# A change to a kernel

A Trainium2 kernel in raw Bass. Each change is traced through the code before it is run; then its result is given, and at the end why.

## The inputs

From the reference program:

~~~python
kernel_name = 'mk_xattn_ffn_d1_seqx_r4_aff8f9'
~~~

The reference program's inputs, by name, type and shape:

~~~text
x: float32 [4, 512, 512]
ctx_1024: float32 [4, 512, 256]
fside_BxSx2_0: float32 [4, 512, 2]
L0_xattn_Wq: float32 [512, 512]
L0_xattn_Wkv: float32 [256, 1024]
L0_xattn_Wout: float32 [512, 512]
L0_xattn_bout: float32 [512]
L0_ffn_w_fc: float32 [2048, 512]
L0_ffn_w_proj: float32 [512, 2048]
~~~

## The kernel

This version passes the check below. Parts that the changes do not touch are left out, as marked.

~~~python
import math
from contextlib import ExitStack
import concourse.bass as bass
from concourse import mybir
F32 = mybir.dt.float32
F32R = mybir.dt.float32r
BF16 = mybir.dt.bfloat16
F16 = mybir.dt.float16
ACT = mybir.ActivationFunctionType
ALU = mybir.AluOpType
AX = mybir.AxisListType
P = 128
BATCH, SEQ, DIM, CTX = 4, 512, 512, 256
HEADS, HEAD = 32, 16
FFN = 4 * DIM
TILES = BATCH * SEQ // P
CHUNKS = SEQ // P
KX, KC = DIM // P, CTX // P
GH = 4
HG = HEADS // GH
GROUPS = BATCH * HG
PAIRS = GROUPS // 2
GW = GH * HEAD
PARTS = 3
STACK = 6 * HEAD
# ... lines 26 to 28 left out
Q_B = 128.0
# ... lines 30 to 35 left out
STACK_SLOTS = 4
STACK_LOADS = DMA * 7
INPUT_SLOTS = 4
QUARTERS = FFN // DIM
O_SLOTS = 2
HALF = FFN // 2
# ... lines 42 to 46 left out
class Region:
    def __init__(self, tensor):
        self.tensor, self.used = tensor, 0
    def take(self, words, dt=F32):
        flat = self.tensor[:, self.used:self.used + words]
        self.used += words
        return flat if dt == F32 else flat.bitcast(dt)
class Memory:
    def __init__(self, nc, stack):
# ... lines 56 to 59 left out
        self.ternary_words = sb("ternary_words", [P, GROUPS * DIM // 2], F32)
# ... lines 61 to 63 left out
        self.wT = self.ternary_words[:].bitcast(F16).rearrange("p (n d) -> p n d", d=DIM)
# ... lines 65 to 68 left out
        self.gammas = sb("gammas", [P, 2], F32)
# ... lines 70 to 73 left out
        with ExitStack() as early:
            rounded = lambda name, n, width: [early.enter_context(nc.sbuf_tensor(f"{name}_{part}", [P, n, width], F32R))[:]
                                              for part in ("high", "low")]
            self.wq_sb, self.wk_sb, self.wv_sb = (
                rounded(name, n, DIM) for name, n in (("wq", KX), ("wk", KC), ("wv", KC)))
            self.xT, self.ctxT = rounded("xT", 2, DIM), rounded("ctxT", 2, CTX)
        self.late_words = sb("late_words", [P, 22 * DIM], F32)
        self.banks = stack.enter_context(nc.psum_tensor("banks", [P, 8, SEQ], F32))
# ... lines 82 to 86 left out
class Project:
    def __init__(self, nc, mem, sem):
        self.nc, self.mem = nc, mem
        low, high = Region(mem.probs_words), Region(mem.attn_words)
        blocks = lambda words, n: words.rearrange("p (k d) -> p k d", k=n)
        self.wq_raw = blocks(low.take(KX * DIM), KX)
        self.wk_raw = blocks(low.take(KC * DIM), KC)
        self.wv_raw = blocks(low.take(KC * DIM), KC)
        self.ffn_piece = low.take(8 * DIM).rearrange("p (i w d) -> p i w d", i=INPUT_SLOTS, w=2)
        self.ffn_abs = blocks(high.take(2 * DIM), 2)
        self.x_sb = blocks(high.take(INPUT_SLOTS * DIM), INPUT_SLOTS)
        self.straight, self.crossed, self.rotated, self.rest = [
            [high.take(DIM) for s in range(2)] for i in range(4)]
        self.ctx_sb = blocks(high.take(INPUT_SLOTS * CTX), INPUT_SLOTS)
        tables = Region(mem.ternary_words)
        self.parts = tables.take(2 * 2 * PARTS * KX * P, BF16).rearrange(
            "p (i s t k r) -> p i s t k r", i=2, s=2, t=PARTS, k=KX)
        self.xn = blocks(tables.take(2 * DIM), 2)
        self.whole, self.over, self.shifted, self.sine, self.neg_sine = [tables.take(TILES * ANGLES) for i in range(5)]
        self.cosine = tables.take(2 * TILES * ANGLES)
# ... lines 107 to 119 left out
        banks = mem.banks
# ... lines 121 to 123 left out
        self.total_bank = banks[:, 7, 0:2]
# ... lines 125 to 137 left out
        self.ctx_low_ready = sem("ctx_low_ready")
# ... lines 139 to 142 left out
        self.total_ready = sem("total_ready")
        self.gamma_step = sem("gamma_step")
# ... lines 145 to 157 left out
        self.ctxT_saved = sem("ctxT_saved")
        self.v_projected = sem("v_projected")
        self.v_saved = sem("v_saved")
        self.projected = [sem(f"{s}_projected") for s in "kq"]
        self.multiplied = [sem(f"{s}_multiplied") for s in "kq"]
        self.summed = [sem(f"{s}_summed") for s in "kq"]
        self.turned = [sem(f"{s}_turned") for s in "kq"]
        self.first_done = [sem(f"{s}_first_done") for s in "kq"]
        self.rest_done = [sem(f"{s}_rest_done") for s in "kq"]
# ... lines 167 to 179 left out
    def load_first(self, sp, x, ctx, pos, wq, wkv):
# ... lines 181 to 183 left out
        sp.dma_start(self.wk_raw, wkv_rows[:, :, 0:DIM]).then_inc(self.w_loaded["wk"], DMA)
        self.load_x(sp, x, 0)
        sp.dma_start(self.wv_raw, wkv_rows[:, :, DIM:2 * DIM]).then_inc(self.w_loaded["wv"], DMA)
# ... lines 187 to 194 left out
    def load_piece(self, sp, w_fc, w_proj, n):
# ... lines 196 to 199 left out
        sp.dma_start(self.ffn_piece[:, i, 1], w_proj.rearrange("(o p) d -> o p d", p=P)[n // 4, :, i * DIM:(i + 1) * DIM]
                     ).then_inc(self.piece_loaded[i], DMA)
    def store_parts(self, sp, n):
# ... lines 203 to 205 left out
        done = [self.first_done, self.second_done, self.third_done]
        for s, part in ((0, 0), (0, 1), (1, 0), (0, 2), (1, 1), (1, 2)):
            sp.wait_ge(done[part][s], n + 1)
# ... lines 209 to 216 left out
    def turn_ctx(self, pe, n):
        pe.wait_ge(self.ctx_loaded[n % INPUT_SLOTS], (n // INPUT_SLOTS + 1) * DMA)
        need(pe, self.ctx_low_ready, n)
# ... lines 220 to 223 left out
    def turn_x(self, pe, n):
        pe.wait_ge(self.xn_ready, n + 1)
        need(pe, self.x_low_ready, n)
        for k in range(KX):
# ... lines 228 to 237 stand in the diff
                    pe.wait_ge(*high[k])
                if low and b == 1:
                    pe.wait_ge(*low[k])
                mm = self.nc.tensor.matmul(out, lhs[a][:, slot, k * P:(k + 1) * P], rhs[b][:, k, :],
                                           start=(a + b + k == 0), stop=(a == 1 and k == count - 1))
        mm.then_inc(done, 1)
    def project_k(self, pe, n):
        first = lambda ready: [(ready, 1)] * KC if n == 0 else None
        pe.wait_ge(self.ctxT_saved, n + 1)
        need(pe, self.multiplied[0], n)
        self.product(pe, self.in_bank[0], self.ctxT, n % 2, self.wk_sb, (self.ctx_low_ready, n + 1), self.projected[0],
                     first(self.w_high_ready), first(self.w_low_ready))
    def project_v(self, pe, n):
        first = lambda ready: [(ready, 2)] * KC if n == 0 else None
# ... lines 252 to 264 stand in the diff
        for k in range(KX):
            mm = self.nc.tensor.transpose(self.turned_bank[s][:, k * P:(k + 1) * P],
                                          self.rotated[s][:, k * P:(k + 1) * P], self.mem.ident[:])
        mm.then_inc(self.turned[s], 1)
    def add_totals(self, pe):
        pe.wait_ge(self.abs_summed, 1)
        pe.wait_ge(self.ones_ready, 1)
        self.nc.tensor.matmul(self.total_bank, self.ones[:], self.abs_sum[:], start=True, stop=True
                              ).then_inc(self.total_ready, 1)
    def sum_ffn(self, dve):
        dve.wait_ge(self.piece_summed, 2 * TILES)
        dve.tensor_reduce(self.abs_sum[:], self.abs_sums[:], AX.X, ALU.add).then_inc(self.abs_summed, 1)
    def weigh_ffn(self, dve):
        mem = self.mem
        dve.wait_ge(self.total_ready, 1)
        dve.tensor_scalar(mem.gammas[:], self.total_bank, 1.0 / (FFN * DIM), None, ALU.mult).then_inc(self.gamma_step, 1)
        dve.wait_ge(self.gamma_step, 1)
        dve.tensor_scalar(self.gamma_eps[:], mem.gammas[:], FFN_EPS, None, ALU.add).then_inc(self.gamma_step, 1)
        dve.wait_ge(self.gamma_step, 2)
        dve.tensor_scalar(mem.limits[:, 0], self.gamma_eps[:], 0.5, None, ALU.mult).then_inc(self.gamma_step, 1)
        dve.tensor_scalar(mem.limits[:, 1], self.gamma_eps[:], -0.5, None, ALU.mult).then_inc(self.gamma_step, 1)
    def make_tables(self, dve):
        flat = self.angle[:].rearrange("p t a f -> p (t a f)")
        done = [0]
        def then(ins, more=1):
            done[0] += more
            ins.then_inc(self.tables_step, 1)
        def settled():
            dve.wait_ge(self.tables_step, done[0])
        def reduce(values):
            then(dve.tensor_scalar(self.whole, values, 1 / (2 * math.pi), ROUNDER, ALU.mult, ALU.add))
# ... lines 296 to 298 left out
            then(dve.scalar_tensor_tensor(self.whole, self.over, -TWO_PI_HIGH, values, ALU.mult, ALU.add))
            settled()
            then(dve.scalar_tensor_tensor(values, self.over, -TWO_PI_LOW, self.whole, ALU.mult, ALU.add))
# ... lines 302 to 305 left out
        for f in range(FREQS):
            then(dve.tensor_scalar(self.angle[:, :, :, f].rearrange("p t a -> p a t"), self.pos_bank,
                                   10000.0 ** (-f / FREQS), None, ALU.mult))
# ... lines 309 to 317 left out
    def negate_sine(self, dve):
        dve.wait_ge(self.sines_ready, 2)
        dve.tensor_scalar(self.neg_sine, self.sine, -1.0, None, ALU.mult).then_inc(self.tables_ready, 1)
# ... lines 321 to 328 left out
    def rope_products(self, dve, n, s):
# ... lines 330 to 333 left out
        dve.wait_ge(self.projected[s], n + 1)
        need(dve, self.summed[s], n)
        dve.tensor_tensor(view(self.straight[s]), view(self.in_bank[s]), table(self.cosine, HEAD), ALU.mult)
        dve.tensor_tensor(pairs(self.crossed[s], 0), pairs(self.in_bank[s], 1), table(self.neg_sine, ANGLES), ALU.mult)
        dve.tensor_tensor(pairs(self.crossed[s], 1), pairs(self.in_bank[s], 0), table(self.sine, ANGLES), ALU.mult
                          ).then_inc(self.multiplied[s], 1)
    def take_first(self, dve, n, s):
        dve.wait_ge(self.turned[s], n + 1)
# ... lines 342 to 344 left out
        dve.tensor_tensor(self.rest[s].rearrange("p (k c) -> p k c", k=KX),
                          self.turned_bank[s].rearrange("p (k c) -> p k c", k=KX),
                          self.part_now(n, s, 0), ALU.subtract).then_inc(self.rest_done[s], 1)
    def weight_low(self, dve, ready, low, raw, high):
        dve.wait_ge(*ready)
        dve.tensor_tensor(low, raw, high.bitcast(F32), ALU.subtract).then_inc(self.w_low_ready, 1)
    def ctx_low(self, dve, n):
        r = n % 2
        dve.wait_ge(self.ctxT_saved, n + 1)
        need(dve, self.v_projected, n - 1)
        dve.tensor_tensor(self.ctxT[1][:, r], self.ctxT_bank, self.ctxT[0][:, r].bitcast(F32), ALU.subtract
                          ).then_inc(self.ctx_low_ready, 1)
    def x_low(self, dve, n):
        r = n % 2
        dve.wait_ge(self.xT_saved, n + 1)
        need(dve, self.projected[1], n - 1)
        dve.tensor_tensor(self.xT[1][:, r], self.xT_bank, self.xT[0][:, r].bitcast(F32), ALU.subtract
                          ).then_inc(self.x_low_ready, 1)
    def save_ctx(self, act, n):
# ... lines 364 to 366 left out
        act.copy(self.ctxT[0][:, r], self.ctxT_bank).then_inc(self.ctxT_saved, 1)
    def save_x(self, act, n):
        r = n % 2
        act.wait_ge(self.x_turned, n + 1)
        need(act, self.projected[1], n - 1)
        act.copy(self.xT[0][:, r], self.xT_bank).then_inc(self.xT_saved, 1)
    def weight_high(self, act, loaded, high, raw, ready):
        act.wait_ge(loaded, DMA)
        act.copy(high, raw).then_inc(ready, 1)
# ... lines 376 to 387 left out
    def save_v(self, act, n):
        act.wait_ge(self.v_projected, n + 1)
        out = self.mem.v_all.rearrange("p (b g) c e -> p b c g e", b=BATCH)[:, n // CHUNKS, n % CHUNKS]
        act.copy(out, self.v_bank.rearrange("p (g e) -> p g e", g=HG)).then_inc(self.v_saved, 1)
    def first_part(self, act, n, s):
        need(act, self.parts_stored[n % 4 // 2], n // 4 * PAIR_STORES)
        act.wait_ge(self.turned[s], n + 1)
        act.copy(self.part_now(n, s, 0), self.turned_bank[s].rearrange("p (k c) -> p k c", k=KX)
                 ).then_inc(self.first_done[s], 1)
    def second_part(self, act, n, s):
        act.wait_ge(self.rest_done[s], n + 1)
# ... lines 399 to 405 left out
    def weight_high_too(self, pool, loaded, high, raw, ready):
        pool.wait_ge(loaded, DMA)
        pool.tensor_copy(high, raw).then_inc(ready, 1)
    def spread(self, pool, n):
# ... lines 410 to 418 left out
        pool.tensor_scalar(self.rstd[:, r, 2:3], self.moments[:, r, 0:1], self.rstd[:, r, 1:2], -1.0, ALU.mult, ALU.mult
                           ).then_inc(self.rstd_ready, 1)
    def sum_products(self, pool, n, s):
        pool.wait_ge(self.multiplied[s], n + 1)
        need(pool, self.turned[s], n)
        pool.tensor_tensor(self.rotated[s], self.straight[s], self.crossed[s], ALU.add).then_inc(self.summed[s], 1)
    def last_part(self, pool, n, s):
        pool.wait_ge(self.second_done[s], n + 1)
        pool.tensor_tensor(self.part_now(n, s, 2), self.rest[s].rearrange("p (k c) -> p k c", k=KX),
                           self.part_now(n, s, 1), ALU.subtract).then_inc(self.third_done[s], 1)
class Attend:
# ... lines 430 to 435 stand in the diff
    def __init__(self, nc, mem, prj, sem):
        self.nc, self.mem, self.prj = nc, mem, prj
        sb, banks = mem.sb, mem.banks
        self.probs = mem.probs_words[:].rearrange("p (c h q) -> p c h q", c=CHUNKS, h=GH)
        self.attnT = mem.attn_words[:].rearrange("p (i q) -> p i q", q=SEQ)
        late = Region(mem.late_words)
        slots = lambda words, n: words.rearrange("p (s q) -> p s q", s=n)
# ... lines 443 to 450 stand in the diff
        self.sums = sb("sums", [P, 2, SUMS], F32)
        self.maxima = sb("maxima", [P, 2, GH * CHUNKS], F32)
        self.neg_max = sb("neg_max", [P, 2, GH * CHUNKS], F32)
        self.max_parts = sb("max_parts", [P, 2, 2 * GH * CHUNKS], BF16)
# ... lines 455 to 479 left out
        self.split_ready = sem("split_ready")
        self.max_turned = sem("max_turned")
# ... lines 482 to 485 left out
        self.o_saved = sem("o_saved")
        self.cut = sem("cut")
        self.ternary_ready = sem("ternary_ready")
        self.inverted = sem("inverted")
# ... lines 490 to 495 stand in the diff
            sp.wait_ge(self.prj.parts_stored[pair], PAIR_STORES * (g // HG + 1))
        need(sp, self.st_ready, (g - STACK_SLOTS + 1) * 16)
        for stack_sb, where, runs in (
            (mem.q_stack, mem.q_parts, ((0, 0, 3), (3, 0, 2), (5, 0, 1))),
            (mem.k_stack, mem.k_parts, ((0, 1, 1), (1, 0, 1), (2, 0, 1), (3, 0, 3))),
        ):
            src = where[g].rearrange("t (d h) c -> (t d) (h c)", h=GH)
            for to, part, count in runs:
                sp.dma_start(stack_sb[to * HEAD:(to + count) * HEAD, slot].rearrange("p h c -> p (h c)"),
                             src[part * HEAD:(part + count) * HEAD]).then_inc(self.stacks_loaded[slot], DMA)
# ... lines 506 to 509 left out
    def load_weight(self, sp, w_fc, w_proj, n):
        half = n % 4 // 2
        need(sp, self.ternary_ready, n - 1)
        if n % 2 == 0:
            sp.dma_start(self.raw[:, 0], w_fc.rearrange("(i h p) d -> h i p d", h=2, p=P)[half, n // 4]
                         ).then_inc(self.raw_loaded[0], DMA)
        else:
            sp.dma_start(self.raw[:, 1].rearrange("p (r c) -> p r c", r=2),
# ... lines 518 to 526 left out
    def load_sums(self, sp, pair):
# ... lines 528 to 531 left out
        heads = self.mem.o_rows[2 * pair:2 * pair + 2].rearrange("g (j t d) q -> t d (g j) q", t=2, d=HEAD)
# ... lines 533 to 538 left out
    def load_quotients(self, sp, pair):
# ... lines 540 to 542 left out
        rows = self.mem.o_rows[2 * pair:2 * pair + 2].rearrange("g (j t d) q -> t (g j) d q", t=2, d=HEAD)
        sp.dma_start(self.numer[:, r], rows[0]).then_inc(self.inverse_loaded[r], DMA)
        sp.dma_start(self.inverse[:, r], self.mem.inverse_rows[pair].unsqueeze(1).to_broadcast([2 * GH, HEAD, SEQ])
# ... lines 546 to 555 left out
    def scores(self, pe, g, j):
        head, slot = j // 2, g % STACK_SLOTS
        if j == 0:
            pe.wait_ge(self.stacks_loaded[slot], (g // STACK_SLOTS + 1) * STACK_LOADS)
        if g == self.EARLY and j == 0:
            pe.wait_ge(self.max_saved, 1)
        if g == self.EARLY and j == 1:
            pe.wait_ge(self.prj.v_saved, TILES)
            pe.wait_ge(self.prj.multiplied[0], TILES)
        need(pe, self.scores_read, (g - self.EARLY) * 2 * GH + j - 1)
        for i in range(2):
            c = j % 2 * 2 + i
            mm = self.nc.tensor.matmul(self.score_slot[j % 2][:, i],
                                       self.mem.q_stack[0:STACK, slot, head, c * P:(c + 1) * P],
                                       self.mem.k_stack[0:STACK, slot, head, :], start=True, stop=True)
        mm.then_inc(self.scores_ready, 1)
    def early_scores(self, pe, i):
        g, head, c = i // (GH * CHUNKS), i // CHUNKS % GH, i % CHUNKS
        if i % (GH * CHUNKS) == 0:
            pe.wait_ge(self.stacks_loaded[g], STACK_LOADS)
        need(pe, self.early_read, i)
        self.nc.tensor.matmul(self.early_bank, self.mem.q_stack[0:STACK, g, head, c * P:(c + 1) * P],
                              self.mem.k_stack[0:STACK, g, head, :], start=True, stop=True).then_inc(self.early_ready, 1)
    def turn_first_max(self, pe):
        pe.wait_ge(self.split_ready, 1)
        self.nc.tensor.transpose(self.early_max_bank, self.max_parts[:, 0], self.mem.identb[:]).then_inc(self.max_turned, 1)
    def turn_max(self, pe, g):
        pe.wait_ge(self.split_ready, g + 1)
        if g > 0:
            pe.wait_ge(self.exp_done, (g - 1) * 16 + self.before_turn + 1)
        self.nc.tensor.transpose(self.max_bank, self.max_parts[:, g % 2], self.mem.identb[:]
                                 ).then_inc(self.max_turned, 1)
    def scores_turned(self, pe, g, k):
        c, head, slot = k // GH, k % GH, g % STACK_SLOTS
        if k == 0:
            if g == 0:
# ... lines 592 to 600 stand in the diff
            pe.wait_ge(self.max_saved, g + 2)
        else:
            pe.wait_ge(self.exp_done, g * 16 + self.before_turn + 1)
        self.nc.tensor.matmul(self.mem.banks[:, self.ST_BANK[k]],
                              self.mem.k_stack[0:STACK + 2, slot, head, c * P:(c + 1) * P],
                              self.mem.q_stack[0:STACK + 2, slot, head, :], start=True, stop=True
                              ).then_inc(self.st_ready, 1)
    def weigh_v(self, pe, g, c):
# ... lines 609 to 614 stand in the diff
            need(pe, self.o_saved, g)
        for j in range(GH):
# ... lines 617 to 630 stand in the diff
            if c > 0 and 0 <= turned < GROUPS:
                self.weigh_v(pe, turned, c - 1)
# ... lines 633 to 639 stand in the diff
    def early_maxima(self, dve, i):
        g, at = i // (GH * CHUNKS), i % (GH * CHUNKS)
        dve.wait_ge(self.early_ready, i + 1)
        dve.tensor_reduce(self.maxima[:, g, at:at + 1], self.early_bank, AX.X, ALU.max).then_inc(self.early_read, 1)
    def row_maxima(self, dve, g, j):
        dve.wait_ge(self.scores_ready, (g - self.EARLY) * 2 * GH + j + 1)
        if j == 0:
            need(dve, self.split_ready, g - 1)
        dve.tensor_reduce(self.maxima[:, g % 2, 2 * j:2 * j + 2], self.score_slot[j % 2], AX.X, ALU.max
                          ).then_inc(self.scores_read, 1)
# ... lines 650 to 657 left out
    def exponentials(self, act, g, k):
        c, head = k // GH, k % GH
        act.wait_ge(self.st_ready, g * 16 + k + 1)
        if head == 0:
            need(act, self.pv_done, (g - 1) * CHUNKS + c + 1)
        act.activation(self.probs[:, c, head, :], self.mem.banks[:, self.ST_BANK[k]], ACT.Exp,
                       scale=1 / math.sqrt(HEAD)).then_inc(self.exp_done, 1)
    def save_max(self, act, g):
        act.wait_ge(self.max_turned, g + 1)
        if g >= 2:
            act.wait_ge(self.max_loaded[(g - 2) % STACK_SLOTS], ((g - 2) // STACK_SLOTS + 1) * DMA)
        act.copy(self.max_rows[:, g % 2], self.max_bank if g else self.early_max_bank).then_inc(self.max_saved, 1)
    def split_maxima(self, pool, g):
        r, half = g % 2, GH * CHUNKS
        if g < self.EARLY:
            pool.wait_ge(self.early_read, (g + 1) * GH * CHUNKS)
        else:
            pool.wait_ge(self.scores_read, (g + 1 - self.EARLY) * 2 * GH)
        pool.tensor_scalar(self.neg_max[:, r], self.maxima[:, r], -1.0, None, ALU.mult).then_inc(self.neg_ready, 1)
        need(pool, self.max_turned, g - 1)
        pool.wait_ge(self.neg_ready, g + 1)
        pool.tensor_scalar(self.max_parts[:, r, 0:half], self.neg_max[:, r], 1.0, None, ALU.mult
                           ).then_inc(self.high_ready, 1)
        pool.wait_ge(self.high_ready, g + 1)
        pool.tensor_tensor(self.max_parts[:, r, half:2 * half], self.neg_max[:, r], self.max_parts[:, r, 0:half],
                           ALU.subtract).then_inc(self.split_ready, 1)
    def ternarise(self, pool, n):
        w, limits = n % 2, self.mem.limits
        if n == 0:
            pool.wait_ge(self.prj.gamma_step, 4)
        pool.wait_ge(self.raw_loaded[w], (n // 2 + 1) * DMA)
        need(pool, self.ternary_ready, n)
        pool.tensor_scalar(self.below[:], self.raw[:, w], limits[:, 1, w:w + 1], None, ALU.is_lt).then_inc(self.cut, 1)
        need(pool, self.wT_turned[w], n // 2 * DMA)
        pool.tensor_scalar(self.ternary[:, w], self.raw[:, w], limits[:, 0, w:w + 1], None, ALU.is_gt
                           ).then_inc(self.cut, 1)
# ... lines 694 to 699 stand in the diff
                         self.mem.v_all[:, g].rearrange("p c (h d) -> p c h d", h=GH)).then_inc(self.v_staged, 1)
    def divide(self, pool, pair):
        pool.wait_ge(self.inverse_loaded[pair % 2], (pair // 2 + 1) * 2 * DMA)
        pool.tensor_tensor(self.attnT[:, pair], self.numer[:, pair % 2], self.inverse[:, pair % 2], ALU.mult
                           ).then_inc(self.divided, 1)
class Rows:
    def __init__(self, nc, mem, att, sem):
        self.nc, self.mem, self.att = nc, mem, att
        sb, late, banks = mem.sb, att.late, mem.banks
        blocks = lambda words, n: words.rearrange("p (k d) -> p k d", k=n)
        self.x1 = [late.take(DIM) for i in range(X1_SLOTS - 1)]
        self.u_parts = late.take(2 * DIM, F16).rearrange("p (s t c) -> p s t c", s=2, t=2)
        self.uT = late.take(U_SLOTS * DIM, F16).rearrange("p (s i r) -> p s i r", s=U_SLOTS, r=P)
        values = Region(mem.v_words)
        self.wout_sb = blocks(values.take(KX * DIM), KX)
        self.bout_sb = values.take(DIM)
        self.x_in = blocks(values.take(2 * DIM), 2)
        self.centred = blocks(values.take(2 * DIM), 2)
        self.u = values.take(DIM)
        self.y = blocks(values.take(2 * DIM), 2)
        self.x1.append(values.take(DIM))
        self.half_max = values.take(2)
        self.h = mem.probs_words[:].rearrange("p (s c) -> p s c", s=H_SLOTS)
        stacks = Region(mem.stack_words)
        self.h_parts = stacks.take(2 * FFN, F16).rearrange("p (s t c) -> p s t c", s=2, t=2)
        self.hT = stacks.take(2 * FFN, F16).rearrange("p (s t k r) -> p s t k r", s=2, t=2, r=P)
# ... lines 726 to 732 left out
        self.gamma_128 = sb("gamma_128", [P, 2], F32)
# ... lines 734 to 743 left out
        self.h_turned = [[sem(f"h_turned_{slot}_{part}") for part in range(2)] for slot in range(2)]
# ... lines 745 to 776 left out
        self.gamma_set = sem("rows_gamma_set")
    def load_bias(self, sp, bout):
        sp.wait_ge(self.att.v_staged, 3 * HG)
        sp.dma_start(self.bout_sb, bout.rearrange("(a d) -> a d", a=1).to_broadcast([P, DIM])
# ... lines 781 to 801 left out
    def turn_last(self, sp, part, half):
        n, k = TILES - 1, FFN // P // 2
        r, done = n % 2, self.h_first if part == 0 else self.parts_ready
        sp.wait_ge(done, n + 1 + half)
# ... lines 806 to 813 left out
    def mix(self, pe, n):
        att = self.att
        pe.wait_ge(att.divided, (n // CHUNKS + 1) * KX)
        if n == 0:
            pe.wait_ge(self.wout_loaded, KX * DMA)
            pe.wait_ge(att.scores_read, (GROUPS - att.EARLY) * 2 * GH)
# ... lines 820 to 838 left out
    def contract(self, pe, n):
# ... lines 840 to 843 left out
        for part in range(2):
            if n < TILES - 1:
                pe.wait_ge(self.h_turned[r][part], (n // 2 + 1) * DMA)
            for k in range(FFN // P):
                if n == TILES - 1 and k % (HALF // P) == 0:
                    pe.wait_ge(self.last_turned[part][k // (HALF // P)], DMA)
                mm = self.nc.tensor.matmul(self.proj_bank[r], self.hT[:, r, part, k], self.projT[:, k // 2, k % 2],
                                           start=(k + part == 0), stop=(part == 1 and k == FFN // P - 1))
# ... lines 852 to 867 left out
    def quantise_u(self, dve, n):
# ... lines 869 to 876 left out
        dve.tensor_scalar(now(2), now(1), -Q_B, None, ALU.mult).then_inc(self.u_step, 1)
        dve.wait_ge(self.u_spread_ready, n + 1)
        dve.scalar_tensor_tensor(now(3), now(1), 0.0, self.u_powers[:, r, 1:2], ALU.mult, ALU.add
# ... lines 880 to 882 left out
        dve.tensor_scalar(self.u, self.centred[:, r], now(2), Q_B, ALU.mult, ALU.min).then_inc(self.u_clipped, 1)
        need(dve, self.fc_ready, (n - U_SLOTS + 1) * QUARTERS)
        need(dve, self.h_ready, (n - U_SLOTS + 1) * QUARTERS)
        dve.scalar_tensor_tensor(self.row_scale[:, n % U_SLOTS], now(0), now(3), self.gamma_128[:, 0:1],
                                 ALU.mult, ALU.mult).then_inc(self.scale_ready, 1)
# ... lines 888 to 890 left out
        dve.tensor_scalar(self.u_parts[:, r, 0], self.u, -Q_B, None, ALU.max).then_inc(self.u_first, 1)
        dve.wait_ge(self.u_first, n + 1)
        dve.scalar_tensor_tensor(self.u_parts[:, r, 1], self.u, -Q_B, self.u_parts[:, r, 0], ALU.max, ALU.subtract
                                 ).then_inc(self.u_ready, 1)
    def statistics(self, dve, n):
        for o in range(QUARTERS):
# ... lines 897 to 899 left out
            dve.bn_stats(self.h_stats[:, o], self.h[:, n % H_SLOTS, o * DIM:(o + 1) * DIM]
# ... lines 901 to 906 left out
    def clip_h(self, dve, n):
# ... lines 908 to 915 left out
        dve.tensor_scalar(scale(2), scale(1), -Q_B, None, ALU.mult).then_inc(self.h_step, 1)
        dve.wait_ge(self.h_spread_ready, n + 1)
        dve.scalar_tensor_tensor(scale(3), scale(1), 0.0, self.h_powers[:, r, 1:2], ALU.mult, ALU.add
                                 ).then_inc(self.h_step, 1)
        dve.wait_ge(self.h_step, n * 5 + 4)
        dve.tensor_scalar(now, now, scale(2), Q_B, ALU.mult, ALU.min).then_inc(self.h_step, 1)
        need(dve, self.y_ready, n - 3)
        dve.scalar_tensor_tensor(self.out_scale[:, n % 4], scale(0), scale(3), self.gamma_128[:, 1:2],
                                 ALU.mult, ALU.mult).then_inc(self.out_scale_ready, 1)
        need(dve, self.h_turned[r][0], n // 2 * DMA)
        dve.wait_ge(self.h_step, n * 5 + 5)
        dve.tensor_scalar(self.h_parts[:, r, 0], now, -Q_B, None, ALU.max).then_inc(self.h_first, 1)
    def second_h(self, dve, n):
# ... lines 929 to 931 left out
        dve.scalar_tensor_tensor(self.h_parts[:, r, 1], now, -Q_B, self.h_parts[:, r, 0], ALU.max, ALU.subtract
# ... lines 933 to 935 left out
    def clip_last(self, dve):
# ... lines 937 to 949 left out
        dve.tensor_scalar(scale(2), scale(1), -Q_B, None, ALU.mult).then_inc(self.h_step, 1)
        dve.wait_ge(self.h_step, n * 5 + 3)
        need(dve, self.h_turned[r][0], n // 2 * DMA)
        for half in range(2):
            dve.tensor_scalar(halves[half], halves[half], scale(2), Q_B, ALU.mult, ALU.min).then_inc(self.last_clipped, 1)
            dve.wait_ge(self.last_clipped, 1 + half)
            dve.tensor_scalar(self.h_parts[:, r, 0, half * HALF:(half + 1) * HALF], halves[half], -Q_B, None, ALU.max
                              ).then_inc(self.h_first, 1)
    def split_last(self, dve):
# ... lines 959 to 962 left out
        for half in range(2):
            part = self.h_parts[:, r, :, half * HALF:(half + 1) * HALF]
            dve.wait_ge(self.h_first, n + 1 + half)
            dve.scalar_tensor_tensor(part[:, 1], halves[half], -Q_B, part[:, 0], ALU.max, ALU.subtract
                                     ).then_inc(self.parts_ready, 1)
        dve.wait_ge(self.h_spread_ready, n + 1)
        dve.scalar_tensor_tensor(scale(3), scale(1), 0.0, self.h_powers[:, r, 1:2], ALU.mult, ALU.add
# ... lines 970 to 972 left out
        dve.scalar_tensor_tensor(self.out_scale[:, n % 4], scale(0), scale(3), self.gamma_128[:, 1:2],
                                 ALU.mult, ALU.mult).then_inc(self.out_scale_ready, 1)
    def finish(self, dve, n):
# ... lines 976 to 978 left out
        dve.scalar_tensor_tensor(self.y[:, n % 2], self.proj_bank[n % 2], self.out_scale[:, n % 4],
                                 self.x1[n % X1_SLOTS], ALU.mult, ALU.add).then_inc(self.y_ready, 1)
# ... lines 981 to 985 left out
    def activate(self, act, n, o):
# ... lines 987 to 990 left out
        act.activation(self.h[:, n % H_SLOTS, o * DIM:(o + 1) * DIM], self.fc_bank[o], ACT.Gelu,
# ... lines 992 to 1000 left out
    def spread_u(self, pool, n):
# ... lines 1002 to 1004 left out
        pool.tensor_scalar(self.u_powers[:, r, 0:1], self.u_moments[:, r, 1:2], 1.0 + FFN_EPS, LN_EPS * FFN_EPS,
                           ALU.mult, ALU.add).then_inc(self.u_eps_added, 1)
# ... lines 1007 to 1018 left out
def xattn_ffn(nc, x, ctx, pos, wq, wkv, wout, bout, w_fc, w_proj, out):
    with ExitStack() as stack:
        def sem(name):
            return stack.enter_context(nc.semaphore(name))
# ... lines 1023 to 1028 stand in the diff
        block = stack.enter_context(nc.Block())
        @block.sync
        def _(sp):
            prj.load_first(sp, x, ctx, pos, wq, wkv)
            prj.set_rows(sp, att.rows_set)
            prj.load_ctx(sp, ctx, 2)
            prj.load_x(sp, x, 2)
            for s in range(TILES + 6):
# ... lines 1037 to 1041 left out
                if s == TILES + 4:
                    sp.wait_ge(prj.projected[1], TILES)
                    att.load_weight(sp, w_fc, w_proj, 0)
                    att.load_weight(sp, w_fc, w_proj, 1)
                if within(s - 5, TILES) and (s - 5) % 2 == 1:
# ... lines 1047 to 1053 stand in the diff
            for s in range(GROUPS + 3):
                if 2 <= s < GROUPS:
                    att.load_weight(sp, w_fc, w_proj, s)
                if STACK_SLOTS <= s < GROUPS:
                    att.load_stacks(sp, s)
# ... lines 1059 to 1092 left out
        def _(pe):
            pe.wait_ge(filled, 4)
            prj.turn_positions(pe)
            prj.turn_ctx(pe, 0)
            prj.project_k(pe, 0)
            prj.turn_x(pe, 0)
# ... lines 1099 to 1104 stand in the diff
                    prj.turn_x(pe, s - 2)
                if within(s - 4, TILES):
# ... lines 1107 to 1131 stand in the diff
                att.tensor_step(pe, s)
                if s >= GROUPS:
                    rows.mix(pe, s - GROUPS)
            for s in range(TILES + 2):
                if s < TILES:
# ... lines 1137 to 1143 left out
        def _(dve):
            plain = lambda t: t.rearrange("p k (g d h) -> p (k g) d h", h=GH, d=HEAD)
            order = lambda t: t.rearrange("p k (g h d) -> p (k g) d h", h=GH, d=HEAD)
# ... lines 1147 to 1154 left out
            prj.negate_sine(dve)
            dve.wait_ge(prj.tables_ready, 1)
            prj.rope_products(dve, 0, 0)
            for k in range(KX):
                prj.weight_low(dve, (prj.wq_high_ready[k % 2], k // 2 + 1), plain(one(prj.wq_sb[1], k)),
# ... lines 1160 to 1198 stand in the diff
                        att.invert_sums(dve, (s - 7) // 2)
                    att.row_maxima(dve, s, j)
            att.save_sums(dve, GROUPS - 3)
            dve.wait_ge(rows.gamma_set, 1)
            rows.add_residual(dve, 0)
# ... lines 1204 to 1233 left out
        def _(act):
            plain = lambda t: t.rearrange("p k (g d h) -> p (k g) d h", h=GH, d=HEAD)
            order = lambda t: t.rearrange("p k (g h d) -> p (k g) d h", h=GH, d=HEAD)
# ... lines 1237 to 1243 left out
            for k in (0, 2):
                prj.weight_high(act, prj.wq_loaded[k], plain(one(prj.wq_sb[0], k)), order(one(prj.wq_raw, k)),
                                prj.wq_high_ready[0])
            prj.save_v(act, 0)
            prj.save_ctx(act, 1)
            prj.normalise(act, 1)
            for s in range(3, TILES + 4):
                if 2 <= s - 2 < TILES:
                    prj.save_ctx(act, s - 2)
                if within(s - 2, TILES):
                    prj.save_x(act, s - 2)
                if within(s - 4, TILES):
# ... lines 1256 to 1261 stand in the diff
                    prj.sum_pieces(act, s - 3)
                if 1 <= s - 3 < TILES:
# ... lines 1264 to 1274 stand in the diff
                        att.save_max(act, s - 1)
                    if k == 3 and s == GROUPS + 1:
                        rows.centre_u(act, 0)
            rows.centre_u(act, 1)
# ... lines 1279 to 1290 left out
        def _(pool):
# ... lines 1292 to 1299 left out
            for s in range(TILES + 4):
# ... lines 1301 to 1307 left out
                if s == 1:
                    plain = lambda t, k: t[:, k:k + 1].rearrange("p k (g d h) -> p (k g) d h", h=GH, d=HEAD)
                    order = lambda t, k: t[:, k:k + 1].rearrange("p k (g h d) -> p (k g) d h", h=GH, d=HEAD)
                    for k in (1, 3):
                        prj.weight_high_too(pool, prj.wq_loaded[k], plain(prj.wq_sb[0], k), order(prj.wq_raw, k),
                                            prj.wq_high_ready[1])
                if s == 3:
# ... lines 1315 to 1330 stand in the diff
                if s < GROUPS:
                    att.ternarise(pool, s)
                if 2 <= s < GROUPS:
                    att.split_maxima(pool, s)
# ... lines 1335 to 1355 left out
_OUTS = [((BATCH, SEQ, DIM), "float32")]
# ... lines 1357 to 1374 left out
~~~

## The check

Each version is built for the chip and then run in the instruction-level simulator with its race detector on. The run must end, and the outputs must be finite and agree with the reference within bounds. A version can fail by a data race, a semaphore race, a deadlock, NaN or inf, wrong values, a read of memory that it has not written, or a refusal by the build. The simulator fills memory that was never written with NaN and refuses most reads of bytes that still belong to an earlier tile. The race detector takes semaphore waits and drains, with what follows from them, as order. Queue order serves between TensorE's matmuls and transposes, except in the row-tile case below; on another engine it does not order a compute instruction's write after an earlier compute instruction's read, whatever the distance. It also counts as data races, when nothing orders them, two engines on one PSUM bank and 32-partition quadrant, reads included; two matmuls from different row tiles of one tiling mode into one bank and quadrant; and two Pool instructions in which different Q7 cores both read or both write the same 16 partitions, the cores being counted from each operand's start partition. A wait on an engine's compute instruction covers its earlier compute instructions. Most reads of SBUF or PSUM bytes last written under another tensor's name are refused, padding included.

## Change 1, to the kernel above

~~~diff
--- before.py
+++ after.py
@@ -228,10 +228,12 @@
             mm = self.nc.tensor.transpose(self.xT_bank[:, k * P:(k + 1) * P], self.xn[:, n % 2, k * P:(k + 1) * P],
                                           self.mem.ident[:])
         mm.then_inc(self.x_turned, 1)
-    def product(self, pe, out, lhs, slot, rhs, low_ready, done, high=None, low=None):
+    def product(self, pe, out, lhs, slot, rhs, low_ready, done, high=None, low=None, between=None):
         count = rhs[0].shape[1]
         for a, b in ((0, 0), (0, 1), (1, 0)):
             if a == 1:
+                if between is not None:
+                    self.att.early_scores(pe, between)
                 pe.wait_ge(*low_ready)
             for k in range(count):
                 if high and a + b == 0:
@@ -252,13 +254,13 @@
         need(pe, self.v_saved, n)
         self.product(pe, self.v_bank, self.ctxT, n % 2, self.wv_sb, (self.ctx_low_ready, n + 1), self.v_projected,
                      first(self.w_high_ready), first(self.w_low_ready))
-    def project_q(self, pe, n):
+    def project_q(self, pe, n, between=None):
         high = [(self.wq_high_ready[k % 2], k // 2 + 1) for k in range(KX)] if n == 0 else None
         low = [(self.w_low_ready, 3 + k) for k in range(KX)] if n == 0 else None
         pe.wait_ge(self.xT_saved, n + 1)
         need(pe, self.multiplied[1], n)
         self.product(pe, self.in_bank[1], self.xT, n % 2, self.wq_sb, (self.x_low_ready, n + 1), self.projected[1],
-                     high, low)
+                     high, low, between)
     def turn_rotated(self, pe, n, s):
         pe.wait_ge(self.summed[s], n + 1)
         need(pe, self.rest_done[s], n)
@@ -430,6 +432,8 @@
     HALFWAY = 8
     EARLY = 2
     SINGLES = EARLY * GH * CHUNKS
+    FIRST_STEP = 10
+    PER_STEP = (3, 3, 3, 4, 4, 4, 4, 4, 3)
     RING = [4 + i % 3 for i in range(15)] + [5, 6]
     TURN_BANK = RING[HALFWAY]
     ST_BANK = RING[:HALFWAY] + RING[HALFWAY + 1:]
@@ -443,8 +447,8 @@
         self.o_ring = slots(late.take(O_SLOTS * SEQ), O_SLOTS)
         self.numer = slots(late.take(2 * SEQ), 2)
         self.inverse = slots(late.take(2 * SEQ), 2)
+        self.raw = slots(late.take(2 * DIM), 2)
         self.v_ones = late.take(2 * CHUNKS * GH * 2 * HEAD).rearrange("p (s c h e) -> p s c h e", s=2, c=CHUNKS, h=GH)
-        self.raw = slots(late.take(2 * DIM), 2)
         self.below = late.take(DIM // 2, F16)
         self.ternary = slots(late.take(DIM, F16), 2)
         self.late = late
@@ -490,6 +494,12 @@
         self.pads_ready = sem("pads_ready")
         self.v_staged = sem("v_staged")
         self.divided = sem("divided")
+    def early_of(self, s):
+        at = s - self.FIRST_STEP
+        if not 0 <= at < len(self.PER_STEP):
+            return []
+        first = sum(self.PER_STEP[:at])
+        return list(range(first, first + self.PER_STEP[at]))
     def load_stacks(self, sp, g):
         mem, slot = self.mem, g % STACK_SLOTS
         for pair in range(2):
@@ -592,9 +602,7 @@
                 pe.wait_ge(self.rows_set, DMA)
             pe.wait_ge(self.max_loaded[slot], (g // STACK_SLOTS + 1) * DMA)
         if g == 0 and k < 3:
-            pe.wait_ge(self.prj.multiplied[1], TILES)
-            for side in range(2):
-                pe.wait_ge(self.prj.rest_done[side], TILES)
+            pe.wait_ge(*((self.prj.multiplied[1], TILES), (self.prj.rest_done[0], TILES), (self.prj.rest_done[1], TILES))[k])
         if k != self.after_turn:
             need(pe, self.exp_done, g * 16 + self.st_before[k] + 1)
         elif g < GROUPS - 1:
@@ -609,6 +617,8 @@
         pe.wait_ge(self.exp_done, g * 16 + GH * (c + 1))
         if c == 0:
             pe.wait_ge(self.v_staged, g + 1)
+            if g < 2:
+                pe.wait_ge(self.pads_ready, g + 1)
             if g == 0:
                 pe.wait_ge(self.prj.gamma_step, 1)
                 pe.wait_ge(self.early_read, self.SINGLES)
@@ -617,14 +627,20 @@
             mm = self.nc.tensor.matmul(self.pv_bank[32 * j:32 * j + 32], self.v_ones[:, g % 2, c, j, :],
                                        self.probs[:, c, j, :], start=(c == 0), stop=(c == CHUNKS - 1))
         mm.then_inc(self.pv_done, 1)
+    def begin(self, pe):
+        self.scores(pe, self.EARLY, 0)
+        self.scores(pe, self.EARLY, 1)
+        self.scores_turned(pe, 0, 0)
+        self.scores_turned(pe, 0, 1)
     def tensor_step(self, pe, s):
         turned, before = s - 2, s - 3
         for c in range(CHUNKS):
-            if 0 <= turned < GROUPS:
+            begun = s == self.EARLY and c == 0
+            if 0 <= turned < GROUPS and not begun:
                 self.scores_turned(pe, turned, 4 * c)
-            if s < GROUPS:
+            if s < GROUPS and not begun:
                 self.scores(pe, s, 2 * c)
-            if 0 <= turned < GROUPS:
+            if 0 <= turned < GROUPS and not begun:
                 self.scores_turned(pe, turned, 4 * c + 1)
             if c == 0 and before >= 0:
                 self.weigh_v(pe, before, CHUNKS - 1)
@@ -633,7 +649,7 @@
             if 0 <= turned < GROUPS:
                 self.scores_turned(pe, turned, 4 * c + 2)
                 self.scores_turned(pe, turned, 4 * c + 3)
-            if s < GROUPS:
+            if s < GROUPS and not begun:
                 self.scores(pe, s, 2 * c + 1)
             if c == 1 and s <= GROUPS:
                 self.turn_max(pe, s - 1)
@@ -694,6 +710,8 @@
         pool.wait_ge(self.cut, n * 2 + 2)
         pool.tensor_tensor(self.ternary[:, w], self.ternary[:, w], self.below[:], ALU.subtract
                            ).then_inc(self.ternary_ready, 1)
+    def set_pads(self, pool, slot):
+        pool.memset(self.v_ones[:, slot, :, :, HEAD:2 * HEAD], 1.0).then_inc(self.pads_ready, 1)
     def stage_v(self, pool, g):
         need(pool, self.pv_done, (g - 1) * CHUNKS)
         pool.tensor_copy(self.v_ones[:, g % 2, :, :, 0:HEAD],
@@ -1023,6 +1041,7 @@
         mem = Memory(nc, stack)
         prj = Project(nc, mem, sem)
         att = Attend(nc, mem, prj, sem)
+        prj.att = att
         rows = Rows(nc, mem, att, sem)
         filled, pads_set = sem("filled"), sem("pads_set")
         within = lambda n, count: 0 <= n < count
@@ -1047,7 +1066,7 @@
                     prj.store_parts(sp, s - 5)
                 if s in (8, 10, 13, 15):
                     att.load_stacks(sp, (8, 10, 13, 15).index(s))
-                if s == TILES + 3:
+                if s == TILES + 2:
                     att.load_max(sp, 0)
             for pair in range(2):
                 sp.wait_ge(prj.parts_stored[pair], PAIR_STORES * BATCH)
@@ -1099,6 +1118,7 @@
             prj.project_v(pe, 0)
             prj.turn_ctx(pe, 1)
             for s in range(3, TILES + 3):
+                early = att.early_of(s)
                 if 2 <= s - 2 < TILES:
                     prj.turn_ctx(pe, s - 2)
                 if within(s - 2, TILES):
@@ -1107,25 +1127,24 @@
                     prj.turn_rotated(pe, s - 4, 0)
                 if 1 <= s - 3 < TILES:
                     prj.project_k(pe, s - 3)
-                if s == TILES + 2:
+                if s == TILES + 1:
                     att.turn_first_max(pe)
-                if s >= 10:
-                    att.early_scores(pe, 3 * (s - 10))
+                if early:
+                    att.early_scores(pe, early[0])
                 if 1 <= s - 3 < TILES:
                     prj.project_v(pe, s - 3)
                 if within(s - 4, TILES):
                     prj.turn_rotated(pe, s - 4, 1)
-                if s >= 10:
-                    att.early_scores(pe, 3 * (s - 10) + 1)
+                if early:
+                    att.early_scores(pe, early[1])
+                inside = early[2] if len(early) == 4 or s == TILES + 2 else None
                 if within(s - 3, TILES):
-                    prj.project_q(pe, s - 3)
-                if s >= 10:
-                    att.early_scores(pe, 3 * (s - 10) + 2)
+                    prj.project_q(pe, s - 3, inside)
+                if early and s < TILES + 2:
+                    att.early_scores(pe, early[-1])
             prj.turn_rotated(pe, TILES - 1, 0)
-            att.early_scores(pe, 27)
+            att.begin(pe)
             prj.turn_rotated(pe, TILES - 1, 1)
-            for i in range(28, att.SINGLES):
-                att.early_scores(pe, i)
             pe.wait_ge(att.early_read, att.SINGLES)
             prj.add_totals(pe)
             for s in range(2, GROUPS + 3):
@@ -1160,39 +1179,40 @@
                                order(one(prj.wq_raw, k)), plain(one(prj.wq_sb[0], k)))
             prj.statistics(dve, 2)
             for s in range(3, TILES + 3):
+                early = att.early_of(s)
                 if within(s - 4, TILES):
                     prj.rope_products(dve, s - 4, 1)
-                if s > 10:
-                    att.early_maxima(dve, 3 * (s - 11) + 2)
+                if att.early_of(s - 1):
+                    att.early_maxima(dve, early[0] - 1)
                 if within(s - 2, TILES):
                     prj.ctx_low(dve, s - 2)
                     prj.x_low(dve, s - 2)
                 if within(s - 4, TILES):
                     prj.take_first(dve, s - 4, 0)
-                if s >= 10:
-                    att.early_maxima(dve, 3 * (s - 10))
+                if early:
+                    att.early_maxima(dve, early[0])
                 if s < TILES:
                     prj.statistics(dve, s)
                 if 1 <= s - 3 < TILES:
                     prj.rope_products(dve, s - 3, 0)
-                if s >= 10:
-                    att.early_maxima(dve, 3 * (s - 10) + 1)
+                if early:
+                    att.early_maxima(dve, early[1])
                 if within(s - 4, TILES):
                     prj.take_first(dve, s - 4, 1)
+                if len(early) == 4 or s == TILES + 2:
+                    att.early_maxima(dve, early[2])
             prj.rope_products(dve, TILES - 1, 1)
-            att.early_maxima(dve, 26)
             prj.take_first(dve, TILES - 1, 0)
-            att.early_maxima(dve, 27)
             prj.sum_ffn(dve)
-            att.early_maxima(dve, 28)
+            att.row_maxima(dve, 2, 0)
             prj.take_first(dve, TILES - 1, 1)
-            for i in range(29, att.SINGLES):
-                att.early_maxima(dve, i)
-            prj.weigh_ffn(dve)
-            dve.wait_ge(prj.gamma_step, 4)
-            dve.tensor_scalar(rows.gamma_128[:], mem.gammas[:], 1 / Q_B, None, ALU.mult).then_inc(rows.gamma_set, 1)
             for s in range(2, GROUPS):
-                for j in range(2 * GH):
+                for j in range(1 if s == 2 else 0, 2 * GH):
+                    if j == 4 and s == 2:
+                        prj.weigh_ffn(dve)
+                        dve.wait_ge(prj.gamma_step, 4)
+                        dve.tensor_scalar(rows.gamma_128[:], mem.gammas[:], 1 / Q_B, None, ALU.mult
+                                          ).then_inc(rows.gamma_set, 1)
                     if j == 1 and s >= 3:
                         att.save_sums(dve, s - 3)
                     if j == 4 and s >= 7 and s % 2 == 1:
@@ -1256,6 +1276,8 @@
                     prj.first_part(act, s - 4, 0)
                 if within(s - 1, TILES):
                     prj.normalise(act, s - 1)
+                if s == TILES + 3:
+                    att.exponentials(act, 0, 0)
                 if within(s - 4, TILES):
                     prj.second_part(act, s - 4, 0)
                 if within(s - 3, TILES):
@@ -1264,11 +1286,15 @@
                     prj.save_v(act, s - 3)
                 if within(s - 4, TILES):
                     prj.first_part(act, s - 4, 1)
+                    if s == TILES + 3:
+                        att.exponentials(act, 0, 1)
                     prj.second_part(act, s - 4, 1)
+                if s == TILES + 1:
+                    att.save_max(act, 0)
                 if s == TILES + 2:
-                    att.save_max(act, 0)
+                    act.preload_act_table(ACT.Exp)
             for s in range(2, GROUPS + 3):
-                for k in range(16):
+                for k in range(2 if s == 2 else 0, 16):
                     if within(s - 2, GROUPS):
                         att.exponentials(act, s - 2, k)
                     if k == att.HALFWAY - 1 and within(s - 1, GROUPS):
@@ -1315,16 +1341,19 @@
                     pool.wait_ge(att.rows_set, DMA)
                 if within(s - 3, TILES):
                     prj.sum_products(pool, s - 3, 0)
+                if s == TILES + 2:
+                    pool.wait_ge(prj.projected[0], TILES)
+                    att.set_pads(pool, 0)
+                if s == TILES + 3:
+                    pool.wait_ge(prj.v_saved, TILES)
+                    att.stage_v(pool, 0)
                 if within(s - 4, TILES):
                     prj.last_part(pool, s - 4, 1)
-                if s == TILES + 1:
+                if s == TILES:
                     att.split_maxima(pool, 0)
-            att.split_maxima(pool, 1)
-            pool.wait_ge(prj.projected[1], TILES)
-            pool.memset(att.v_ones, 1.0).then_inc(att.pads_ready, 1)
-            pool.wait_ge(att.pads_ready, 1)
-            pool.wait_ge(prj.v_saved, TILES)
-            att.stage_v(pool, 0)
+                if s == TILES + 2:
+                    att.split_maxima(pool, 1)
+            att.set_pads(pool, 1)
             for s in range(GROUPS + 1):
                 if s >= 2:
                     att.stage_v(pool, s - 1)
~~~

### Trace

1. The diff, hunk by hunk.
   - `product`/`project_q` gain `between`: one early score inside a q projection, before the `a == 1` pass (in_bank[1], early_bank).
   - `FIRST_STEP`, `PER_STEP`, `early_of`: schedule for the 32 early scores.
   - `raw` now comes before `v_ones` in `late_words`.
   - `scores_turned`: for g 0, each k below 3 gets one wait instead of three.
   - `weigh_v`: adds a `pads_ready` wait for g < 2.
   - `begin`, `tensor_step`: four score calls move ahead of the last rotated transpose.
   - `set_pads`: the memset is split per slot.
   - `prj.att = att`; `load_max(sp, 0)` moves from SP step 19 to 18.
   - PE loop: `turn_first_max` moves from step 18 to 17; early scores are respread.
   - DVE: early maxima are respread, row maximum (2,0) comes early, `weigh_ffn` comes at j 4.
   - ACT: exponentials (0,0) and (0,1) come at step 19, `save_max(0)` at 17, plus a table preload.
   - Pool: splits at steps 16 and 18, pads 0 at 18, `stage_v(0)` at 19, pads 1 after the loop.

2. Early count. `PER_STEP` sums to 3·3 + 5·4 + 3 = 32 = SINGLES. Steps 10, 11, 12 take 0-2, 3-5, 6-8; step 13 takes 9-12; step 14 takes 13-16; step 17 takes 25-28; step 18 takes 29-31. On PE a three-entry step issues [0], [1] and then [-1]; a four-entry step puts [2] inside; step 18 puts 31 inside and skips the tail. DVE takes the previous step's last as `early[0] - 1`, then [0], [1], and [2] when there are four entries or at step 18. Both cover 0..31 in order.

3. Does `between` stop PE? At step 14, i = 15 needs early_read 15, which is maximum 14. DVE issues that in step 14 before `take_first(10, 1)`, after `rope_products(11, 0)`, which waits on `projected[0]` from earlier in PE's same step. No cycle. The group open in in_bank[1] would suffer only if early_bank shared its bank, which step 5 excludes.

4. Late layout in words: o_ring 0-1023, numer 1024-2047, inverse 2048-3071, raw 3072-4095, v_ones 4096-5119. The early tensors: wq high and low 0-4095, wk high 4096-5119. `set_pads(0)` waits on `projected[0]` at TILES, after the last read of wk. `raw` lies in wq low and its load waits on `projected[1]` at TILES. The swap is consistent with the earlier memset. Slot 0's lower half comes from `stage_v(0)` and its upper half from `set_pads(0)`; the new `pads_ready` wait covers slot 1 as well.

5. Where is `early_max_bank`? Its defining line is left out, but the printed waits locate it. There are eight banks.
   - Full 512-word users are xT_bank, in_bank[0], in_bank[1], v_bank, turned_bank[0], turned_bank[1] and early_bank (a [128, 512] score). ctxT_bank needs 256 words, so it takes the eighth bank.
   - `RING` uses 4, 5, 6. The three g 0 waits put in_bank[1] in 4 and the turned banks in 5 and 6. `total_bank` is bank 7, and `weigh_v`'s wait on `early_read` places early_bank there.
   - `scores(2, 1)` waits on `v_saved` and `multiplied[0]`, so v_bank and in_bank[0] are its pair. That leaves xT_bank and ctxT_bank for `scores(2, 0)`, whose explicit wait is `max_saved, 1`.
   - Elimination agrees: after `turn_first_max` the code before the change issued early scores, `project_v(15)`, both rotated transposes and `project_q(15)` with no `max_saved` wait. Any of their banks would have put PE writes against ACT's read. in_bank[0] would have raced with `rope_products(15, 0)`. So the maximum sits in the bank of xT or of ctxT.

6. What ordered that bank before the change? `turn_first_max` came at step 18 after `project_k(15)`. That call waits on `ctxT_saved` 16, `ctx_low_ready` 16 and `multiplied[0]` 15. The last comes from `rope_products(dve, 14, 0)`, issued in DVE step 17 after `ctx_low(15)` and `x_low(15)`. A wait on a DVE instruction covers its earlier ones, and `x_low(15)` itself waits on `xT_saved` 16. Both possible banks were fully read.

7. And after it? At PE step 17 the order is `turn_ctx(15)`, `turn_x(15)`, `turn_rotated(13, 0)`, `project_k(14)`, `turn_first_max`. The relevant waits:
   - `project_k(14)`: `ctxT_saved` 15, `ctx_low_ready` 15, `multiplied[0]` 14. These are tile 14 reads and DVE step 16.
   - `turn_x(15)`: `xn_ready` 16 (`normalise(act, 15)`, ACT step 16) and `x_low_ready` 15.
   - `turn_rotated(13, 0)`: `summed[0]` 14, `rest_done[0]` 13, both reachable from step 16.
   - `turn_first_max`: `split_ready` 1. Pool now splits at the end of its step 16 on `early_read` 16, maximum 15, from DVE step 14.

   Some Pool lines of step 16 are left out, but PE itself fills both banks with tile 15 in step 17. The reads are `save_ctx(15)` and `save_x(15)` in ACT step 17, and `ctx_low(15)` and `x_low(15)` in DVE step 17, each depending on those fills. None of the waits above reaches them.

8. Consequence. PE writes tile 15 into ctxT_bank and xT_bank, then transposes the maxima into one of those banks while ACT and DVE may still be reading it. The Trainium skill's PSUM page says that a TensorE write with another engine's read in one bank and quadrant collides even at disjoint columns. The check counts that as a data race. `save_max(act, 0)` at the end of ACT step 17 orders ACT's own later read only, not the write before it.

9. Deadlock at the tail? `begin` needs `max_saved` 1 (ACT 17), stack 2 (SP 13), `v_saved` 16 (ACT 18), `max_loaded[0]` (SP 18), `multiplied[1]` 16 and `rest_done[0]` 16. The last needs `first_part(15, 0)`, which ACT issues before `exponentials(0, 0)`. DVE reaches `take_first(15, 0)` before its row maximum. `exponentials(0, 1)` needs st_ready 2, which does not need `first_part(15, 1)`. No cycle.

10. The single waits per k: k 0, 1, 2 use banks 4, 5, 6, matching `multiplied[1]`, `rest_done[0]`, `rest_done[1]`. That closes. The first exponentials write words 0-1023 of `probs_words`, which is old wq_raw, last read in the first tiles. `weigh_ffn` at j 4 needs `total_ready` from `add_totals`, issued before PE step 2 of the main loop, so it can proceed.

11. Weighing. The schedule counts, layout swap, pads and tail waits hold. The fault is the earlier `turn_first_max`: it lost the cover of `project_k(15)` and follows the tile 15 transposes with no wait on their readers. The remaining doubt is the unseen placement of `early_max_bank`, which the waits confine to two banks that are both exposed. The forecast is a data race in PSUM, met at PE step 17.

Verdict before the run: it fails with a data race (chance of passing: 10 in 100).

### Result

The version failed with a data race.

~~~text
PsumBankConflict: PSUM bank conflict (core 0): PE WRITE(banks) and the earlier Activation READ(banks) both use PSUM bank 1, partitions 0-31, and nothing orders them: the earlier instruction is Activation instruction #147 and engine PE is only synchronized with Activation instructions through #146.
Prior Instruction I-8680 : ACT TensorCopy wait:S[v_projected]>=14 out=[dt.float32r@ctxT_high_set+256:[[512, 128], [1, 256]]] in=[dt.float32@banks_set+512:[[4096, 128], [1, 256]]]  update:S[ctxT_saved]++1
Current Instruction I-2081 :  PE Matmult wait:S[split_ready]>=1 out=[dt.bfloat16@banks_set+1536:[[8192, 32], [1, 128]]] in=[dt.bfloat16@identb_set:[[128, 128], [1, 128]], dt.bfloat16@max_parts_set:[[64, 128], [1, 32]]] start_tensor_calc=True stop_tensor_calc=True is_transpose=True tile_size=(128, 32) tile_position=(0, 0)  update:S[max_turned]++1
~~~

## Trying a fix

Steps 7 and 8 found it: ACT #147 is `save_ctx(15)` reading bank 1, PE the early `turn_first_max`. It needs `ctxT_saved` and `ctx_low_ready` at 16. Step 10 misses a deadlock: `weigh_v(0, 0)` awaits `gamma_step` before `scores(2, 3)`, which DVE awaits before `weigh_ffn`.

~~~diff
--- before.py
+++ after.py
@@ -1129,4 +1129,6 @@
                     prj.project_k(pe, s - 3)
                 if s == TILES + 1:
+                    pe.wait_ge(prj.ctxT_saved, TILES)
+                    pe.wait_ge(prj.ctx_low_ready, TILES)
                     att.turn_first_max(pe)
                 if early:
@@ -1209,5 +1211,5 @@
             for s in range(2, GROUPS):
                 for j in range(1 if s == 2 else 0, 2 * GH):
-                    if j == 4 and s == 2:
+                    if j == 3 and s == 2:
                         prj.weigh_ffn(dve)
                         dve.wait_ge(prj.gamma_step, 4)
~~~

Both readers of bank 1 now precede the transpose. Their own waits need only PE work from step 16 and `turn_ctx(15)`, so no cycle arises. With `weigh_ffn` at j 3, DVE needs only `scores(2, 2)`, which PE issues before `weigh_v(0, 0)`; the gamma count then arrives. The risk left is a later fault in code that never ran, above all the bank placement behind the split waits. Chance of passing: 80 in 100.

The patched version passed the check.

The pass confirms that the patched version is free of the reported race and ends; it was not run on a chip. It cures the fault. `ctx_low` itself waits for `ctxT_saved` 16, so the wait for `ctx_low_ready` would do alone. The change survives, but PE now waits in step 17 until `save_ctx(15)` and `ctx_low(15)` have read bank 1. The move to j 3 was not tested alone: the deadlock rests on the code.

## Why change 1 failed

The deciding rule is the one from the PSUM skill page in step 8: it goes by bank and quadrant, so disjoint columns are no defence. Before the change the waits inside `project_k(15)` protected the transpose; after it `split_ready` says nothing of that tile's readers.

On a chip an overlap would raise `PSUM_COLLISION` and could corrupt ACT's read, so this is not only the checker's objection.

The trace in hindsight. Steps 5 to 8 decided it; step 5 rested on left-out bank lines, and the message settles its doubt: bank 1, the ctxT bank.

Step 10 is false: "so it can proceed". By the code, DVE gives `gamma_step` 1 at j 4, after `row_maxima(2, 3)`, and PE waits for it in `weigh_v(0, 0)`, before the `scores(2, 3)` which that maximum needs. No run showed this deadlock, which lay behind the race.

Step 11 is false with it: "tail waits hold". The patched version lacks this cycle, since `weigh_ffn` comes at j 3, before `row_maxima(2, 3)`.

To carry over. When a PE write into a shared PSUM bank moves earlier, list the waits of the calls it now precedes and check that every other engine's earlier access to the same bank and quadrant is still ordered before it. When a DVE block moves into a loop, place its increments against PE's waits and the scores PE issues after them.
